# A change to a kernel

A Trainium2 kernel in raw Bass. Each change is traced through the code before it is run; then its result is given, and at the end why.

## The inputs

From the reference program:

~~~python
kernel_name = 'mk_macaron_d1_jaxref_r8_a7ddfe'
_drawn_inputs = setup_inputs
def setup_inputs(seed: int=0):
    np.random.seed(seed)
    _w = jnp.asarray
    def _L0_attn_setup():
        import jax, jax.numpy as jnp
        import numpy as np
        H = 32
        DN = 128
        DR = 64
        DV = 128
        DQ = DN + DR
        HID = 512
        NEG_INF = -1e+30
        key = jax.random.key(seed)
        k0, k1, k2, k3 = jax.random.split(key, 4)
        B, S = (4, 128)
        hidden_states = jax.random.normal(k0, (B, S, HID), dtype=jnp.float32)
        wq = jax.random.normal(k1, (HID, H * DQ), dtype=jnp.float32) * 0.02
        wkv = jax.random.normal(k2, (HID, H * (DN + DV) + DR), dtype=jnp.float32) * 0.02
        wo = jax.random.normal(k3, (H * DV, HID), dtype=jnp.float32) * 0.02
        return {'hidden_states': hidden_states, 'wq': wq, 'wkv': wkv, 'wo': wo}
    _L0_attn_in = _L0_attn_setup()
    def _L0_ffn_setup():
        import jax, jax.numpy as jnp
        import numpy as np
        BATCH, SEQ, D = (2, 256, 512)
        K, TOPK, RANK = (64, 16, 16)
        ALPHA = 32.0
        SCALING = ALPHA / RANK
        key = jax.random.key(seed)
        k1, k2, k3, k4 = jax.random.split(key, 4)
        x = jax.random.normal(k1, (BATCH, SEQ, D), dtype=jnp.float32)
        A = jax.random.normal(k2, (K, RANK, D), dtype=jnp.float32) * 0.02
        B = jax.random.normal(k3, (K, D, RANK), dtype=jnp.float32) * 0.02
        Wr = jax.random.normal(k4, (K, D), dtype=jnp.float32) * 0.02
        return {'x': x, 'A': A, 'B': B, 'Wr': Wr}
    _L0_ffn_in = _L0_ffn_setup()
    _d = {'L0_attn_hidden_states': _L0_attn_in['hidden_states'], 'L0_attn_wq': _L0_attn_in['wq'], 'L0_attn_wkv': _L0_attn_in['wkv'], 'L0_attn_wo': _L0_attn_in['wo'], 'L0_ffn_A': _L0_ffn_in['A'], 'L0_ffn_B': _L0_ffn_in['B'], 'L0_ffn_Wr': _L0_ffn_in['Wr']}
    _x0 = _d['L0_attn_hidden_states']
    _d['L0_attn_hidden_states'] = jax.random.normal(jax.random.fold_in(jax.random.key(seed), 1), (4, 256, 512), dtype=_x0.dtype)
    del _x0
    return _d
def setup_inputs(seed=0):
    import zlib
    import numpy as np
    out = dict(_drawn_inputs(seed))
    spreads = {}
    factors = {'L0_attn_wq': 4.189, 'L0_ffn_A': 2.73, 'L0_ffn_Wr': 2.896}
    for name, (base, spread) in spreads.items():
        noise = np.random.default_rng([zlib.crc32(name.encode()), seed]).standard_normal(out[name].shape)
        drawn = base * np.exp(spread * noise) if base else spread * noise
        out[name] = jnp.asarray(drawn.astype(out[name].dtype))
    for name, factor in factors.items():
        out[name] = (out[name] * factor).astype(out[name].dtype)
    return out
~~~

## The kernel

This version passes the check below. Parts that the changes do not touch are left out, as marked.

~~~python
from contextlib import ExitStack
import concourse.bass as bass
from concourse import mybir
F32 = mybir.dt.float32
F32R = mybir.dt.float32r
ALU = mybir.AluOpType
ACT = mybir.ActivationFunctionType
P = 128
D = 512
KD = D // P
TOKENS = 1024
NT = TOKENS // P
SEQ = 256
HALF = TOKENS // 2
TH = NT // 2
HEADS = 32
DH = 128
PAIRS = HEADS // 2
EXPERTS = 64
RANK = 16
TOPK = 16
KR = EXPERTS * RANK
NR = KR // P
UPW = EXPERTS + KR
WARM = 10
DC = 4
CHUNKS = ((0, 384), (384, 768), (768, UPW))
FIRST = ((0, 384), (384, UPW))
HEAD = (0, 1, 1, 0)
B11, B21, B12, B22, T1, T2, T3, N4 = range(8)
S3, A11, A12, A22, S1, S2, S4 = range(7)
A21 = S3
# ... lines 33 to 35 left out
V_WEIGHT = (A11, A12, S2, S3, A22, S1, S4)
V_TOKEN = (B11, B21, T2, T3, N4, T1, B22)
V_ACC = (0, 2, 5, 6)
# ... lines 39 to 45 stand in the diff
KEPT = (B22, B11, B21, T3, T1, T2, N4)
OG = PAIRS // 2
OGROUPS = 7 * OG
# ... lines 49 to 54 stand in the diff
TAKEN = -3.0e38
BIG = 3.0e38
def build_macaron(nc, x_in, up_w, down_w, wqk, wv, wo, out):
    ctx = ExitStack()
    with ctx:
        base = 2048
        where = {}
        def place(name, shape, dtype, at=None):
            nonlocal base
            size = 4
            for n in shape[1:]:
                size *= n
            off = base if at is None else at
            if at is None:
                base += -(-size // 32) * 32
            where[name] = off
            return nc.alloc_sbuf_tensor_at(name, shape, dtype, offset=off)
        x = place("x", [P, NT, D], F32)
# ... lines 73 to 78 left out
        ring0 = place("ring0", [P, 2, 2, D], F32R)
        stage = {g: place(f"stage_w{g}", [P, 7, 2 * DH], F32) for g in "qk"}
        upT_hi = place("upT_hi", [P, KD, UPW], F32R)
        upT_lo = place("upT_lo", [P, KD, UPW], F32R)
        downT_hi = place("downT_hi", [P, NR, D], F32R)
        downT_lo = place("downT_lo", [P, NR, D], F32R)
        v = place("v", [P, 2, 2, 2, 2 * DH], F32R)
        v_raw = place("v_raw", [P, 2, 2, 2 * DH], F32)
        s1 = place("s1", [P, HALF], F32)
        s2 = place("s2", [P, HALF], F32)
        s7 = {g: place(f"s7{g}", [P, HALF], F32) for g in "qk"}
        xa = place("xa", [P, D], F32)
# ... lines 91 to 110 left out
        at = where["upT_hi"]
# ... lines 112 to 117 left out
        at = where["downT_hi"]
# ... lines 119 to 126 left out
        hT_hi = place("hT_hi", [P, NR, P], F32R, at=where["v"])
        hT_lo = place("hT_lo", [P, NR, P], F32R, at=where["v"] + 4 * NR * P)
        hg = place("hg", [P, KR], F32, at=where["v_raw"])
        xT_hi = place("xT_hi", [P, KD, P], F32R, at=where["s7q"])
        xT_lo = place("xT_lo", [P, KD, P], F32R, at=where["s7k"])
        xn = place("xn", [P, D], F32, at=where["s2"])
        xT1_hi = place("xT1_hi", [P, KD, P], F32R, at=where["s1"])
        xT1_lo = place("xT1_lo", [P, KD, P], F32R, at=where["xa"])
        stage_v = [place("stage_v0", [P, 7, 2, D], F32, at=where["wq_hi"]),
                   place("stage_v1", [P, 7, 2, D], F32, at=where["upT_hi"] + 16 * D)]
        ring = [ring0, place("ring1", [P, 2, 2, D], F32R, at=where["upT_hi"])]
        at = where["upT_hi"] + 16 * D + 56 * D
        ring.append(place("ring2", [P, 2, 2, D], F32R, at=at))
        vs2 = place("vs2", [P, TH, D], F32, at=at + 16 * D)
        vs17 = place("vs17", [P, TH, D], F32, at=where["s1"])
        out_hl = [place("out_hl0", [P, 2, 2, 2, 2 * DH], F32R, at=at + 32 * D),
                  place("out_hl1", [P, 2, 2, 2, 2 * DH], F32R, at=where["v"])]
        out_raw = [place("out_raw0", [P, 2, 2, 2 * DH], F32, at=at + 48 * D),
                   place("out_raw1", [P, 2, 2, 2 * DH], F32, at=where["v_raw"])]
        keep_v = nc.dram_tensor("keep_v", [PAIRS, 2, 2, P, 2 * 2 * DH], F32, kind="Internal").ap()
        keep_vraw = nc.dram_tensor("keep_vraw", [PAIRS, 2, 2, P, 2 * DH], F32, kind="Internal").ap()
        half1_raw = place("half1_raw", [P, 2, 2, HALF], F32, at=where["xc_lo"] + 4 * 2 * HALF * B12)
        comb_raw = place("comb_raw", [P, 4, 2, HALF], F32, at=where["xc_lo"] + 4 * 2 * HALF * T1)
# ... lines 150 to 158 stand in the diff
        for i, a in enumerate((early, at, at + slot, at + 3 * slot)):
            o_hi.append(place(f"o_hi{i}", [P, 2, HALF], F32R, at=a))
            o_lo.append(place(f"o_lo{i}", [P, 2, HALF], F32R, at=a + slot // 2))
            o_raw.append(place(f"o_raw{i}", [P, 2, HALF], F32, at=a + slot // 2))
        for i, a in enumerate((at + 4 * slot, at + 5 * slot, at + 2 * slot)):
            ow_hi.append(place(f"ow_hi{i}", [P, 4, 2 * P], F32R, at=a))
            ow_lo.append(place(f"ow_lo{i}", [P, 4, 2 * P], F32R, at=a + slot // 2))
            ow_raw.append(place(f"ow_raw{i}", [P, 4, 2 * P], F32, at=a + slot // 2))
        csum = [place("csum0", [P, HALF], F32, at=at + 6 * slot), place("csum1", [P, HALF], F32, at=where["xa"])]
        os17 = place("os17", [P, 2, HALF], F32, at=where["v"])
        os2 = place("os2", [P, 2, HALF], F32, at=where["v"] + 8 * HALF)
        keep_o = {b: nc.dram_tensor(f"keep_o{b}", [PAIRS, P, HALF], F32, kind="Internal").ap() for b in KEPT}
# ... lines 171 to 174 left out
        downT2_hi = place("downT2_hi", [P, NR, D], F32R, at=where["xc_hi"])
        downT2_lo = place("downT2_lo", [P, NR, D], F32R, at=where["xc_hi"] + 4 * NR * D)
        keep_up = [nc.dram_tensor(f"keep_up{i}", [P, KD * UPW], F32, kind="Internal").ap() for i in range(2)]
        keep_down = [nc.dram_tensor(f"keep_down{i}", [P, NR * D], F32, kind="Internal").ap() for i in range(2)]
# ... lines 179 to 185 left out
        names = """x0_loaded x1_loaded xr_loaded up0_loaded up1_loaded up2_loaded up3_loaded
# ... lines 187 to 194 left out
            kept upagain_loaded downagain_loaded comb_step comb_hi comb_split
# ... lines 196 to 199 left out
            qx_ready kx_ready qy_ready ky_ready q_snap k_snap q_sum k_sum
            scores_ready smax_ready exp_done rinv_ready p_ready pT_ready pT_hi_done pT_split
            q_hi_done q_split q22_split k_hi_done k_split k22_split
# ... lines 203 to 209 stand in the diff
        down_loaded = [s[f"down{c}_loaded"] for c in range(DC)]
        def down_chunk(tensor, c):
            return tensor[:, c * NR // DC:(c + 1) * NR // DC, :].rearrange("p k n -> p (k n)")
        def wait_alone(eng, sem, value):
            if not isinstance(value, int):
                value = eng.to_reg(value)
                eng.wait_ge(s["half_ready"], 1)
            eng.wait_ge(sem, value)
        def mm3(dst, a_hi, a_lo, b_hi, b_lo, first, last, onto=False):
            nc.tensor.matmul(dst, a_hi, b_lo, start=first, stop=False, skip_group_check=onto)
            nc.tensor.matmul(dst, a_lo, b_hi, start=False, stop=False, skip_group_check=onto)
            return nc.tensor.matmul(dst, a_hi, b_hi, start=False, stop=last, skip_group_check=onto)
# ... lines 222 to 226 left out
        def pe_ffn_up_first(pe):
            pe.wait_ge(s["xT_split"], 1)
            for k in range(KD):
                if k == KD - 1:
                    pe_ffn_transpose(pe, 1)
                for c, (a, b) in enumerate(CHUNKS):
# ... lines 233 to 236 left out
                    last = mm3(ub[c][:, 0:b - a], xT_hi[:, k, :], xT_lo[:, k, :],
                               upT_hi[:, k, a:b], upT_lo[:, k, a:b], k == 0, k == KD - 1)
                    if k == KD - 1:
                        last.then_inc(s["up_ready"], 1)
        def pe_ffn_up(pe, n, entry=False):
            pe.wait_ge(s["xT_split"], n + 1)
            for c, (a, b) in enumerate(CHUNKS):
# ... lines 244 to 268 left out
        def pe_ffn_down(pe, n, dst=fb, first=False, last_tile=False, again=False):
# ... lines 270 to 292 left out
        def pe_m1(pe, g, p):
# ... lines 294 to 296 left out
            product(g, acc[g], A11, B11, False).then_inc(s[f"{g}x_ready"], 1)
        def pe_m2(pe, g, p):
# ... lines 299 to 302 left out
            product(g, yz, A12, B21, False).then_inc(s[f"{g}y_ready"], 1)
        def pe_m6(pe, g, p):
            pe.wait_ge(s[f"{g}_snap"], 3 * p + 1)
            product(g, acc[g], S2, T2, True).then_inc(s[f"{g}x_ready"], 1)
        def pe_m7(pe, g, p, free=None):
# ... lines 308 to 311 left out
            product(g, yz, S3, T3, False).then_inc(s[f"{g}y_ready"], 1)
        def pe_m4(pe, g, p):
            pe.wait_ge(s[f"{g}_snap"], 3 * p + 3)
            product(g, yz, A22, N4, True).then_inc(s[f"{g}y_ready"], 1)
        def pe_m5(pe, g, p):
            pe.wait_ge(s[f"{g}_snap"], 3 * p + 2)
            product(g, acc[g], S1, T1, True).then_inc(s[f"{g}x_ready"], 1)
        def pe_m3(pe, g, p):
            pe.wait_ge(s[f"w{g}_split"], 2 * p + 2)
            pe.wait_ge(s[f"{g}_sum"], 3 * p + 3)
            product(g, acc[g], S4, B22, True).then_inc(s[f"{g}x_ready"], 1)
# ... lines 323 to 334 left out
        def pe_v(pe, g, i, c):
# ... lines 336 to 363 left out
            cols = slice(c * P, (c + 1) * P)
# ... lines 365 to 372 left out
        def pe_o(pe, m, c):
            i, g = divmod(m, OG)
            if c == 0:
                if m % 2 == 0:
                    pe.wait_ge(s["wo_split"], m // 2 + 1)
                pe.wait_ge(s["o_split"], m + 1)
                if g == 0:
                    if i == 0:
                        pe.wait_ge(s["k_split"], 3 * PAIRS)
                    elif i == 1:
                        pe.wait_ge(s["pT_split"], 8 * PAIRS)
# ... lines 384 to 396 left out
            for a in range(2):
                cols = slice(a * P, (a + 1) * P)
# ... lines 399 to 402 left out
        def pe_back(pe, r):
            if r == 0:
                pe.wait_ge(s["av_copied"], 4 * PAIRS)
            else:
                pe.wait_ge(s["ct_added"], r)
            if r % 2 == 0:
                if r < 6:
                    pe.wait_ge(s["o_sum"], r + 2)
                else:
                    pe.wait_ge(s["o_c12"], 2)
            for k in range(2):
                t = 2 * (r % 2) + k
                for a in range(2):
                    last = nc.tensor.transpose(ct[:, (2 * k + a) * P:(2 * k + a + 1) * P],
                                               csum[a][:, t * P:(t + 1) * P], ident[:])
            last.then_inc(s["ct_ready"], 1)
        def pe_scores(pe, p, j):
# ... lines 420 to 425 left out
            for b in range(2):
                nc.tensor.matmul(sp[b][:, 0:P], raw["q"][:, j, b * P:(b + 1) * P],
                                 raw["k"][:, j, b * P:(b + 1) * P], start=True, stop=True)
                mm3(sp[b][:, P:3 * P], hi["q"][:, j, b * P:(b + 1) * P],
                    lo_t["q"][:, j, b * P:(b + 1) * P], hi["k"][:, j, b * SEQ:(b + 1) * SEQ],
                    lo_t["k"][:, j, b * SEQ:(b + 1) * SEQ], True, True).then_inc(s["scores_ready"], 1)
# ... lines 432 to 439 left out
        def pe_attend(pe, p, j):
# ... lines 441 to 448 left out
            cols = slice(head * DH, (head + 1) * DH)
# ... lines 450 to 517 left out
        def act_att_transposed_half1(act, t, src=lb):
            cols = slice((t - TH) * P, (t - TH + 1) * P)
# ... lines 520 to 522 left out
            act_copy(xc_hi[:, B12:B22 + 1, :, cols].rearrange("p i k t -> p (i k) t"),
                     src[:, :].rearrange("p (k t) -> p k t", k=KD)).then_inc(s["xaT_hi_done"], 1)
        def act_combined(act, t):
            cols = slice((t - TH) * P, (t - TH + 1) * P)
            act.wait_ge(s["comb_step"], 6 * (t - TH + 1))
            act_copy(xc_hi[:, T1:N4 + 1, :, cols].rearrange("p i k t -> p (i k) t"),
                     comb_raw[:, :, :, cols].rearrange("p i k t -> p (i k) t")).then_inc(s["comb_hi"], 1)
# ... lines 530 to 544 left out
        def act_rounded(g, i, src):
            act_copy(raw[g][:, i, :].rearrange("p (b t) -> p b t", b=2), first_blocks(src))
            act_copy(unit_tile(hi, g, i), to_split(src, g)).then_inc(s[f"{g}_hi_done"], 1)
        def act_snap1(act, g, p):
# ... lines 549 to 553 left out
            act_copy(s1[:, :], acc[g][:, :]).then_inc(s[f"{g}_snap"], 1)
        def act_snap2(act, g, p):
# ... lines 556 to 560 left out
            act_copy(s2[:, :], acc[g][:, :]).then_inc(s[f"{g}_snap"], 1)
# ... lines 562 to 584 left out
        def wait_stored(eng, g, block, c):
            uses = 2 * g + block // 2
            if uses > 0:
                eng.wait_ge(s[f"stored{block % 2}_{c}"], 32 * uses)
        def act_v_weight(act, n):
# ... lines 590 to 597 left out
            if V_WEIGHT[i] in (S1, S2, S3, S4):
                act.wait_ge(s["v_weight_sum"], 4 * g + {S1: 1, S2: 2, S3: 3, S4: 4}[V_WEIGHT[i]])
            act_copy(ring[n % SLOTS][:, 0, :, :], stage_v[min(g, 1)][:, V_WEIGHT[i], :, :]).then_inc(s["v_weight_hi"], 1)
        def act_v_snap(act, g, i, c):
            name, dst = {0: ("v_snap1", vs17), 2: ("v_snap2", vs2), 3: ("v_snap7", vs17)}[i]
# ... lines 603 to 609 left out
            act_copy(dst[:, c, :], v_bank(i, c)[:, :]).then_inc(s[name], 1)
# ... lines 611 to 716 left out
                    act_c21(act, "k", p + 1)
                else:
                    act_c12(act, "k", p + 1)
# ... lines 720 to 749 stand in the diff
            act_copy(o_hi[n][:, :, :].rearrange("p c n -> p (c n)"),
                     o_raw[n][:, :, :].rearrange("p c n -> p (c n)")).then_inc(s["o_hi_s"], 1)
        def act_o_snap(act, name, dst, i):
            act.wait_ge(s["o_used"], OG * (i + 1))
            for a in range(2):
                act_copy(dst[:, a, :], (oacc if i in O_ACC else oyz)[a][:, :]).then_inc(s[name], 1)
        def act_output(act):
            for m in range(7, OGROUPS):
# ... lines 758 to 768 left out
            act.wait_ge(s["o_used"], OGROUPS)
            for a in range(2):
                act_copy(csum[a][:, :], oacc[a][:, :]).then_inc(s["o_c12"], 1)
        def lo(dst, src, hi):
            return nc.vector.tensor_tensor(dst, src, hi.bitcast(F32), ALU.subtract)
        def dve_stats(dve, n, which, src):
            stats, var = (s["stats_a"], s["var_a"]) if which == 0 else (s["stats_b"], s["var_b"])
            nc.vector.bn_stats(st[which][:, :], src).then_inc(stats, 1)
            wait_alone(dve, stats, n + 1)
            nc.vector.bn_aggr(mv[which][:, :], st[which][:, :]).then_inc(var, 1)
        def dve_normalise(dve, n, which, src):
            dst, root, done = ((xn, s["rstd_a"], s["xn_ready"]) if which == 0
                               else (xa, s["rstd_b"], s["xa_ready"]))
            dve.wait_ge(root, n + 1)
            nc.vector.tensor_scalar(dst[:, :], src, mv[which][:, 0:1], rstd[which][:, :],
                                    ALU.subtract, ALU.mult).then_inc(done, 1)
        def dve_ffn_transposed(dve, n, xT_hi=xT_hi, xT_lo=xT_lo):
            dve.wait_ge(s["xT_hi_done"], n + 1)
            lo(xT_lo[:, :, :].rearrange("p k t -> p (k t)"), tb[:, :],
# ... lines 788 to 793 left out
        def dve_att_transposed_half1(dve, t):
            h = t - TH
            cols = slice(h * P, (h + 1) * P)
# ... lines 797 to 802 left out
            nc.vector.tensor_tensor(t1, b12, f32(xc_hi, B11), ALU.subtract).then_inc(s["comb_step"], 1)
            nc.vector.tensor_tensor(t3, b22, b12, ALU.subtract).then_inc(s["comb_step"], 1)
            dve.wait_ge(s["comb_step"], n + 1)
            nc.vector.tensor_tensor(t1, t1, f32(xc_lo, B11), ALU.subtract).then_inc(s["comb_step"], 1)
            dve.wait_ge(s["comb_step"], n + 3)
            nc.vector.tensor_tensor(t2, b22, t1, ALU.subtract).then_inc(s["comb_step"], 1)
            dve.wait_ge(s["comb_step"], n + 4)
            nc.vector.tensor_tensor(n4, f32(xc_hi, B21), t2, ALU.subtract).then_inc(s["comb_step"], 1)
            lo(xc_lo[:, B12:B22 + 1, :, cols].rearrange("p i k t -> p (i k) t"),
               half1_raw[:, :, :, cols].rearrange("p i k t -> p (i k) t"),
               xc_hi[:, B12:B22 + 1, :, cols].rearrange("p i k t -> p (i k) t")).then_inc(s["xaT_split"], 1)
            dve.wait_ge(s["comb_step"], n + 5)
            nc.vector.tensor_tensor(n4, n4, f32(xc_lo, B21), ALU.add).then_inc(s["comb_step"], 1)
        def dve_combined(dve, t):
            cols = slice((t - TH) * P, (t - TH + 1) * P)
            dve.wait_ge(s["comb_hi"], t - TH + 1)
            lo(xc_lo[:, T1:N4 + 1, :, cols].rearrange("p i k t -> p (i k) t"),
               comb_raw[:, :, :, cols].rearrange("p i k t -> p (i k) t"),
               xc_hi[:, T1:N4 + 1, :, cols].rearrange("p i k t -> p (i k) t")).then_inc(s["comb_split"], 1)
# ... lines 822 to 855 left out
        def dve_combine(dve, n, row, src=fb):
            dve.wait_ge(s["down_ready"], n + 1)
            dve.wait_ge(s["ginv_ready"], n + 1)
            nc.vector.scalar_tensor_tensor(row, src[:, :], ginv[:, :], row,
                                           ALU.mult, ALU.add).then_inc(s["combined"], 1)
# ... lines 861 to 864 left out
        def dve_softmax_max(dve, u, j):
            sp = sps[j % 2]
            for b in range(2):
                wait_alone(dve, s["scores_ready"], 2 * u + b + 1)
# ... lines 869 to 884 left out
        def dve_low(dve, g, p, i, src):
            dve.wait_ge(s[f"{g}_hi_done"], 4 * p + i + 1)
            lo(unit_tile(lo_t, g, i), to_split(src, g), unit_tile(hi, g, i)).then_inc(s[f"{g}_split"], 1)
        def dve_c11_sum(dve, g, p):
            dve.wait_ge(s[f"{g}y_ready"], 3 * p + 1)
            wait_alone(dve, s[f"{g}_snap"], 3 * p + 1)
            nc.vector.tensor_tensor(yz[:, :], yz[:, :], s1[:, :], ALU.add).then_inc(s[f"{g}_sum"], 1)
# ... lines 892 to 894 left out
        def dve_c21_sum(dve, g, p):
            dve.wait_ge(s[f"{g}y_ready"], 3 * p + 3)
            wait_alone(dve, s[f"{g}_snap"], 3 * p + 2)
            nc.vector.tensor_tensor(yz[:, :], yz[:, :], s2[:, :], ALU.add).then_inc(s[f"{g}_sum"], 1)
# ... lines 899 to 901 left out
        def dve_c22(dve, g, p):
            dve.wait_ge(s[f"{g}x_ready"], 4 * p + 3)
            wait_alone(dve, s[f"{g}_snap"], 3 * p + 3)
            nc.vector.tensor_tensor(s7[g][:, :], acc[g][:, :], s7[g][:, :], ALU.add).then_inc(s[f"{g}_sum"], 1)
        def dve_c12(dve, g, p):
            dve_low(dve, g, p, 3, acc[g][:, :])
        def dve_v_sum(dve, g, block, c):
# ... lines 909 to 913 left out
            if c % 2 == 0:
                dst = v_src(block, c)
            else:
                wait_stored(dve, g, block, c)
                dst = out_plain(block, c)
            nc.vector.tensor_tensor(dst, a, b, ALU.add).then_inc(s["v_sum"], 1)
        def dve_v_low(dve, g, block, c):
            dve.wait_ge(s["v_hi_done"], low_count(g, block, c))
            lo(out_high(block, c, 1), v_src(block, c), out_high(block, c, 0)).then_inc(s["v_low"], 1)
# ... lines 923 to 936 left out
        def dve_prob_transposed(dve, u, j):
            sp = sps[j % 2]
            for b in range(2):
                dve.wait_ge(s["pT_hi_done"], 2 * u + b + 1)
                lo(pT_lo[:, b, :], sp[b][:, 0:2 * P], pT_hi[:, b, :]).then_inc(s["pT_split"], 1)
# ... lines 942 to 981 left out
                elif j == 3:
                    dve_c12(dve, "k", p + 1)
# ... lines 984 to 1005 stand in the diff
            dve.wait_ge(s[("o_snap1", "o_snap7", "o_snap2")[block]], 2)
            if block > 0:
                dve.wait_ge(s["ct_ready"], 2 * block)
            for a in range(2):
                nc.vector.tensor_tensor(csum[a][:, :], (oacc if i in O_ACC else oyz)[a][:, :],
                                        (os2 if block == 2 else os17)[:, a, :], ALU.add).then_inc(s["o_sum"], 1)
        def dve_back(dve, r):
            t = (4, 0, 4, 0)[r // 2] + 2 * (r % 2)
            cols = slice(0, 2 * P) if r // 2 in (0, 3) else slice(2 * P, D)
            dve.wait_ge(s["ct_ready"], r + 1)
            nc.vector.tensor_tensor(x[:, t:t + 2, cols], ct[:, :].rearrange("p (t n) -> p t n", t=2),
# ... lines 1017 to 1036 stand in the diff
                    dve_o_weight(dve, m // 2)
                dve_o_tokens(dve, m)
            dve_ffn_transposed(dve, NT)
        def pool_rstd(pool, n, which):
# ... lines 1041 to 1043 left out
            nc.gpsimd.tensor_scalar(ve[which][:, :], mv[which][:, 1:2], EPS, 1.0, ALU.add,
# ... lines 1045 to 1048 left out
        def pool_split(pool, hi, lo_, raw, hi_done, hi_count, done):
            nc.gpsimd.tensor_copy(hi, raw).then_inc(hi_done, 1)
            pool.wait_ge(hi_done, hi_count)
            nc.gpsimd.tensor_tensor(lo_, raw, hi.bitcast(F32), ALU.subtract).then_inc(done, 1)
# ... lines 1053 to 1058 left out
        def pool_t3(pool, p):
            pool_att(pool, p, T3, "comb_t3", B22, B12, ALU.subtract, (("av_copied", 4 * p + 2),))
        def pool_t1_t2(pool, p):
            pool_att(pool, p, T1, "comb_t1", B12, B11, ALU.subtract, (("av_copied", 4 * p + 3),))
            pool_att(pool, p, T2, "comb_t2", T3, B11, ALU.add, (("comb_t3", p + 1),))
        def pool_n4(pool, p):
            pool_att(pool, p, N4, "comb_n4", B21, T2, ALU.subtract, (("av_copied", 4 * p + 4), ("comb_t2", p + 1)))
        def pool_w_operands(pool, g, p):
            pool.wait_ge(s[f"w{g}_loaded"], 16 * (p + 1))
            n, t = 4 * p, stage[g]
            def add(out, a, b, op, after):
# ... lines 1070 to 1072 left out
            add(S1, A21, A22, ALU.add, 0)
# ... lines 1074 to 1076 left out
        def pool_w_split(pool, g, p, part):
# ... lines 1078 to 1082 left out
            if not isinstance(p, int) or p > 0:
                wait_alone(pool, s[f"{g}x_ready"], 4 * p - 1 + part)
# ... lines 1085 to 1088 left out
        V_SUMS = ((S1, A21, A22, ALU.add, 0), (S2, S1, A11, ALU.subtract, 1),
                  (S3, A11, A21, ALU.subtract, 0), (S4, A12, S2, ALU.subtract, 2))
        def pool_v_sum(pool, g, n, slices=1):
            t = stage_v[min(g, 1)]
            dst, a, b, op, after = V_SUMS[n]
# ... lines 1094 to 1163 left out
        def pool_c22(pool, g, p):
            pool.wait_ge(s[f"{g}_hi_done"], 4 * p + 3)
            nc.gpsimd.tensor_tensor(unit_tile(lo_t, g, 2), to_split(s7[g][:, :], g),
                                    unit_tile(hi, g, 2).bitcast(F32), ALU.subtract).then_inc(s[f"{g}22_split"], 1)
        def pool_pair(pool, p, first=False, last_w=False, final=False):
# ... lines 1169 to 1181 left out
                pool_n4(pool, p)
                return
            pool_c22(pool, "q", p + 1)
# ... lines 1185 to 1199 stand in the diff
                          att_tile(op)).then_inc(s[f"kept_o{op}"], 16)
        def load_tokens(sp_, m):
            i, g = divmod(m, OG)
            op, n = O_TOKEN[i], m % O_SLOTS
            if m >= O_SLOTS:
                sp_.wait_ge(s["o_used"], m - O_SLOTS + 1)
            elif m == 1:
                sp_.wait_ge(s["kx_ready"], 4 * PAIRS)
            last = g == OG - 1
            sp_.wait_ge(s[f"kept_o{op}"], 16 * min(2 * g + 2, LAST))
            count = 1 if last else 2
            sp_.dma_start(o_raw[n][:, 0:count, :],
                          keep_o[op][2 * g:2 * g + count, :, :].rearrange("c p n -> p c n")).then_inc(s[f"o_loaded{n}"], 16)
            if last:
                sem, value = {B22: ("av_copied", 4 * LAST + 1), B11: ("av_copied", 4 * LAST + 3),
                              B21: ("av_copied", 4 * PAIRS), T3: ("comb_t3", PAIRS), T1: ("comb_t1", PAIRS),
                              T2: ("comb_t2", PAIRS), N4: ("comb_n4", PAIRS)}[op]
                sp_.wait_ge(s[sem], value)
                sp_.dma_start(o_raw[n][:, 1, :], att_tile(op)).then_inc(s[f"o_loaded{n}"], 16)
        def load_wo_first(sp_, k):
# ... lines 1220 to 1227 stand in the diff
                              keep_v[bass.ds(p, 1), half, b, :, :].rearrange("o p n -> (o p) n")).then_inc(s[f"v{half}_loaded"], 16)
                sp_.dma_start(v_raw[:, half, b, :],
                              keep_vraw[bass.ds(p, 1), half, b, :, :].rearrange("o p n -> (o p) n")).then_inc(s[f"v{half}_loaded"], 16)
# ... lines 1231 to 1233 left out
        def store_v(sp_, g, block):
            row, half = V_BLOCKS[block]
            for c in range(TH):
# ... lines 1237 to 1242 left out
                for h in range(2):
                    pair = 4 * g + 2 * row + h
                    if c % 2 == 0:
                        dst, src = keep_v[pair, half, c // 2], out_hl[block % 2][:, c // 2, h, :, :].rearrange("p l n -> p (l n)").bitcast(F32)
                    else:
                        dst, src = keep_vraw[pair, half, c // 2], out_raw[block % 2][:, c // 2, h, :]
                    sp_.dma_start(dst, src).then_inc(s[f"stored{block % 2}_{c}"], 16)
# ... lines 1250 to 1252 left out
        def load_pair(sp_, p, first=False, last=0, final=False):
# ... lines 1254 to 1275 left out
        def _(sync):
# ... lines 1277 to 1287 left out
            for i, t in enumerate((upT_hi, upT_lo)):
                sync.dma_start(keep_up[i], t[:, :, :].rearrange("p k n -> p (k n)").bitcast(F32)).then_inc(s["kept"], 16)
            sync.wait_ge(s["down_split"], DC)
            for i, t in enumerate((downT_hi, downT_lo)):
                sync.dma_start(keep_down[i], t[:, :, :].rearrange("p k n -> p (k n)").bitcast(F32)).then_inc(s["kept"], 16)
# ... lines 1293 to 1317 left out
            with sync.Fori(1, PAIRS - 3) as p:
                load_pair(sync, p)
            load_pair(sync, PAIRS - 3, last=1)
            load_tokens(sync, 0)
# ... lines 1322 to 1348 stand in the diff
            with sync.Fori(0, NT // 2) as t:
                sync.wait_ge(s["combined"], NT + NT // 2 + 1 + t)
                sync.dma_start(out[bass.ds(t, 1), :, :].rearrange("o p d -> (o p) d"), xt(t)).then_inc(s["out_stored"], 16)
            sync.wait_ge(s["out_stored"], 16 * NT)
        @block.gpsimd
        def _(pool):
# ... lines 1355 to 1369 left out
            for c in range(DC):
                pool.wait_ge(s["down_hi"], c + 1)
                nc.gpsimd.tensor_tensor(down_chunk(downT_lo, c), down_chunk(downT_raw, c),
                                        down_chunk(downT_hi, c).bitcast(F32),
                                        ALU.subtract).then_inc(s["down_split"], 1)
# ... lines 1375 to 1406 left out
            pool_pair(pool, 0, first=True)
            with pool.Fori(1, PAIRS - 2) as p:
# ... lines 1409 to 1415 stand in the diff
        def _(pe):
            pe.wait_ge(s["warm_zeroed"], 1)
# ... lines 1418 to 1427 left out
            pe_ffn_down(pe, 0, dst=ub[0], first=True)
# ... lines 1429 to 1452 left out
            pe_att_transpose(pe, NT - 1, dst=vyz[3])
# ... lines 1454 to 1483 left out
            pe_pair(pe, 0, first=True)
            with pe.Fori(1, PAIRS - 1) as p:
# ... lines 1486 to 1502 stand in the diff
            pe_back(pe, 7)
            pe_ffn_down(pe, NT, again=True)
# ... lines 1505 to 1513 left out
            pe_ffn_down(pe, 2 * NT - 1, dst=lb, last_tile=True, again=True)
        @block.scalar
        def _(act):
            act.wait_ge(up_loaded[0], 16)
            for part in range(2):
                a, b = FIRST[part]
                act_copy(upT_hi[:, 0, a:b], upT_raw[:, 0, a:b]).then_inc(s["up_hi"], 1)
                if part == 0:
                    act_ffn_transposed(act, 0)
            for k in range(1, KD):
                act.wait_ge(up_loaded[k], 16)
                act_copy(upT_hi[:, k, :], upT_raw[:, k, :]).then_inc(s["up_hi"], 1)
# ... lines 1526 to 1598 left out
        def _(dve):
# ... lines 1600 to 1602 left out
            for part, (a, b) in enumerate(FIRST):
                dve.wait_ge(s["up_hi"], part + 1)
                nc.vector.tensor_tensor(upT_lo[:, 0, a:b], upT_raw[:, 0, a:b], upT_hi[:, 0, a:b].bitcast(F32),
                                        ALU.subtract).then_inc(s["up_split"], 1)
                if part == 0:
                    dve_ffn_transposed(dve, 0)
            for k in range(1, KD):
                dve.wait_ge(s["up_hi"], k + 2)
                nc.vector.tensor_tensor(upT_lo[:, k, :], upT_raw[:, k, :], upT_hi[:, k, :].bitcast(F32),
                                        ALU.subtract).then_inc(s["up_split"], 1)
# ... lines 1613 to 1617 left out
            def step(t, n, att=True, last=False, early=False, stats=True, half1=False, combined=None, opening=False,
                     src=ub, down=fb, at=xt):
# ... lines 1620 to 1708 left out
def kernel(L0_attn_hidden_states, L0_attn_wq, L0_attn_wkv, L0_attn_wo, L0_ffn_A, L0_ffn_B, L0_ffn_Wr):
# ... lines 1710 to 1714 left out
    wq, wkv, wo = (np.asarray(v) for v in (L0_attn_wq, L0_attn_wkv, L0_attn_wo))
# ... lines 1716 to 1733 left out
~~~

## The check

Each version is built for the chip and then run in the instruction-level simulator with its race detector on. The run must end, and the outputs must be finite and agree with the reference within bounds. A version can fail by a data race, a semaphore race, a deadlock, NaN or inf, wrong values, a read of memory that it has not written, or a refusal by the build. The simulator fills memory that was never written with NaN and refuses most reads of bytes that still belong to an earlier tile.

## Change 1, to the kernel above

~~~diff
--- before.py
+++ after.py
@@ -39,7 +39,6 @@
 V_FIRST = (0, 1, 3)
 V_BLOCKS = ((0, 0), (1, 0), (1, 1), (0, 1))
 SLOTS = 3
-O_WEIGHT = (A11, A12, S2, S3, S1, A22, S4)
 O_TOKEN = (B11, B21, T2, T3, T1, N4, B22)
 O_ACC = (0, 2, 4, 6)
 O_FIRST = (0, 1, 3)
@@ -49,6 +48,10 @@
 O_SLOTS = 4
 W_SLOTS = 3
 LAST = PAIRS - 1
+WO_LOADS = {1: ("a11", 2), 2: ("a11", 3), 3: ("a11", 0), 4: ("a11", 1), 5: ("a12", 0), 6: ("a12", 1), 7: ("a21", 0),
+            8: ("a22", 0), 9: ("a12", 2), 10: ("a21", 1), 11: ("a22", 1), 12: ("a12", 3), 13: ("a21", 2),
+            14: ("a22", 2), 15: ("a21", 3), 16: ("a22", 3)}
+PIECES = tuple(WO_LOADS.values())
 EPS = 1e-5
 SCALE = float(128 + 64) ** -0.5
 MASKED = -1e30
@@ -150,9 +153,10 @@
         downT_raw = place("downT_raw", [P, NR, D], F32, at=where["xc_hi"] + 4 * 2 * HALF * T1)
         upT_raw = place("upT_raw", [P, KD, UPW], F32, at=where["xc_lo"] + 4 * 2 * HALF * B12)
         wo_raw = place("wo_raw", [P, 4, PAIRS, 2 * P], F32, at=where["xc_hi"])
-        wo_s1 = place("wo_s1", [P, PAIRS, 2 * P], F32, at=where["upT_hi"])
-        WO = {A11: wo_raw[:, 0, :, :], A21: wo_raw[:, 1, :, :], A12: wo_raw[:, 2, :, :], A22: wo_raw[:, 3, :, :],
-              S1: wo_s1[:, :, :], S2: wo_raw[:, 0, :, :], S4: wo_raw[:, 2, :, :]}
+        wo_s3 = place("wo_s3", [P, PAIRS, 2 * P], F32, at=where["upT_hi"])
+        WO = {"a11": wo_raw[:, 0, :, :], "a21": wo_raw[:, 1, :, :], "a12": wo_raw[:, 2, :, :], "a22": wo_raw[:, 3, :, :],
+              "s1": wo_raw[:, 1, :, :], "s2": wo_raw[:, 0, :, :], "s3": wo_s3[:, :, :], "s4": wo_raw[:, 2, :, :]}
+        O_OPERAND = ("a11", "a12", "s2", "s3", "s1", "a22", "s4")
         slot = 2 * 2 * P * 16
         at = where["wq_hi"]
         o_hi, o_lo, o_raw, ow_hi, ow_lo, ow_raw = [], [], [], [], [], []
@@ -203,7 +207,7 @@
             av_ready av_copied comb_t3 comb_t1 comb_t2 comb_n4
             kept_o0 kept_o1 kept_o2 kept_o3 kept_o4 kept_o5 kept_o6 kept_o7
             o_loaded0 o_loaded1 o_loaded2 o_loaded3 o_hi_s o_split o_used
-            wo_first0 wo_first1 wo_a11 wo_a21 wo_a22 wo_a12 wo_hi_s wo_split wo_s1_s wo_s3_s wo_s2_s wo_s4_s
+            wo_first0 wo_first1 wo_piece0 wo_piece1 wo_piece2 wo_piece3 wo_hi_s wo_split wo_s1_s wo_s3_s wo_s2_s wo_s4_s
             o_snap1 o_snap2 o_snap7 o_sum o_c12 ct_ready ct_added""".split()
         s = {n: ctx.enter_context(nc.semaphore(n)) for n in names}
         up_loaded = [s[f"up{k}_loaded"] for k in range(KD)]
@@ -720,30 +724,27 @@
         def o_weight_src(k):
             i, h = divmod(k, 4)
             if k < 2:
-                return ow_raw[k][:, :, :]
-            return (WO[O_WEIGHT[i]] if O_WEIGHT[i] != S3 else wo_raw[:, 1, :, :])[:, 4 * h:4 * h + 4, :]
+                return ow_raw[k][:, :, :].rearrange("p c n -> p (c n)")
+            return wo_rows(O_OPERAND[i], h)
+        def wait_piece(eng, name, h):
+            n = PIECES.index((name, h))
+            eng.wait_ge(s[f"wo_piece{n % 4}"], 16 * (n // 4 + 1))
+        def wo_rows(op, h):
+            return WO[op][:, 4 * h:4 * h + 4, :].rearrange("p c n -> p (c n)")
         def act_o_weight(act, k):
             i, h = divmod(k, 4)
             if k < 2:
                 act.wait_ge(s[f"wo_first{k}"], 16)
-            elif i == 0:
-                act.wait_ge(s["wo_a11"], 16)
-            elif i == 1:
-                act.wait_ge(s["wo_a12"], 16)
-            elif i == 2:
-                act.wait_ge(s["wo_s2_s"], h + 1)
-            elif i == 3:
-                act.wait_ge(s["wo_s3_s"], h + 1)
-            elif i == 4:
-                act.wait_ge(s["wo_s1_s"], h + 1)
-            elif i == 6:
-                act.wait_ge(s["wo_s4_s"], h + 1)
+            elif i in (0, 1, 5):
+                wait_piece(act, O_OPERAND[i], h)
+            else:
+                act.wait_ge(s[f"wo_{O_OPERAND[i]}_s"], h + 1)
             if k >= W_SLOTS:
                 act.wait_ge(s["o_used"], 2 * (k - W_SLOTS) + 2)
             elif k == 2:
                 act.wait_ge(s["kx_ready"], 4 * PAIRS)
             act_copy(ow_hi[k % W_SLOTS][:, :, :].rearrange("p c n -> p (c n)"),
-                     o_weight_src(k).rearrange("p c n -> p (c n)")).then_inc(s["wo_hi_s"], 1)
+                     o_weight_src(k)).then_inc(s["wo_hi_s"], 1)
         def act_o_tokens(act, m):
             act.wait_ge(s[f"o_loaded{m % O_SLOTS}"], o_loaded_count(m))
             n = m % O_SLOTS
@@ -984,22 +985,28 @@
         def dve_o_weight(dve, k):
             n = k % W_SLOTS
             dve.wait_ge(s["wo_hi_s"], k + 1)
-            lo(ow_lo[n][:, :, :].rearrange("p c n -> p (c n)"), o_weight_src(k).rearrange("p c n -> p (c n)"),
+            lo(ow_lo[n][:, :, :].rearrange("p c n -> p (c n)"), o_weight_src(k),
                ow_hi[n][:, :, :].rearrange("p c n -> p (c n)")).then_inc(s["wo_split"], 1)
         def dve_o_tokens(dve, m):
             n = m % O_SLOTS
             dve.wait_ge(s["o_hi_s"], m + 1)
             lo(o_lo[n][:, :, :].rearrange("p c n -> p (c n)"), o_raw[n][:, :, :].rearrange("p c n -> p (c n)"),
                o_hi[n][:, :, :].rearrange("p c n -> p (c n)")).then_inc(s["o_split"], 1)
-        def wo_rows(op, h):
-            t = wo_raw[:, 1, :, :] if op in (A21, S3) else WO[op]
-            return t[:, 4 * h:4 * h + 4, :].rearrange("p c n -> p (c n)")
+        def dve_o_s3(dve, h):
+            for a in ("a11", "a21"):
+                wait_piece(dve, a, h)
+            if h == 0:
+                dve.wait_ge(s["scores_ready"], 8 * PAIRS)
+            nc.vector.tensor_tensor(wo_rows("s3", h), wo_rows("a11", h), wo_rows("a21", h), ALU.subtract).then_inc(s["wo_s3_s"], 1)
         def dve_o_s2(dve, h):
             dve.wait_ge(s["wo_s3_s"], h + 1)
-            nc.vector.tensor_tensor(wo_rows(S2, h), wo_rows(S1, h), wo_rows(A11, h), ALU.subtract).then_inc(s["wo_s2_s"], 1)
+            wait_piece(dve, "a22", h)
+            nc.vector.tensor_tensor(wo_rows("s2", h), wo_rows("a22", h), wo_rows("s3", h), ALU.subtract).then_inc(s["wo_s2_s"], 1)
+        def dve_o_s1(dve, h):
+            nc.vector.tensor_tensor(wo_rows("s1", h), wo_rows("a21", h), wo_rows("a22", h), ALU.add).then_inc(s["wo_s1_s"], 1)
         def dve_o_s4(dve, h):
             dve.wait_ge(s["wo_s2_s"], h + 1)
-            nc.vector.tensor_tensor(wo_rows(S4, h), wo_rows(A12, h), wo_rows(S2, h), ALU.subtract).then_inc(s["wo_s4_s"], 1)
+            nc.vector.tensor_tensor(wo_rows("s4", h), wo_rows("a12", h), wo_rows("s2", h), ALU.subtract).then_inc(s["wo_s4_s"], 1)
         def dve_o_sum(dve, block):
             i = (1, 4, 5)[block]
             dve.wait_ge(s["o_used"], OG * (i + 1))
@@ -1017,20 +1024,24 @@
                                     x[:, t:t + 2, cols], ALU.add).then_inc(s["ct_added"], 1)
         def dve_output(dve):
             for m in range(7, OGROUPS):
-                if m in (9, 11, 13, 15):
-                    dve_o_s2(dve, (m - 9) // 2)
+                if m in (13, 15, 17, 20):
+                    dve_o_s3(dve, (13, 15, 17, 20).index(m))
+                elif m in (14, 16, 18, 21):
+                    dve_o_s2(dve, (14, 16, 18, 21).index(m))
                 elif m in (25, 27, 29, 31):
-                    dve_o_s4(dve, (m - 25) // 2)
+                    dve_o_s1(dve, (m - 25) // 2)
+                elif m in (33, 35, 37, 39):
+                    dve_o_s4(dve, (m - 33) // 2)
                 elif m in (19, 43, 51):
                     dve_o_sum(dve, {19: 0, 43: 1, 51: 2}[m])
-                elif m in (22, 24, 46, 48):
-                    dve_back(dve, {22: 0, 24: 1, 46: 2, 48: 3}[m])
-                elif m == 52:
+                elif m in (23, 24, 47, 48):
+                    dve_back(dve, {23: 0, 24: 1, 47: 2, 48: 3}[m])
+                elif m == 53:
                     dve_back(dve, 4)
-                elif m == 53:
+                elif m == 54:
                     dve.wait_ge(s["ct_added"], 5)
                     dve_stats(dve, NT, 0, xt2(0))
-                elif m == 54:
+                elif m == 55:
                     dve_normalise(dve, NT, 0, xt2(0))
                     dve_back(dve, 5)
                 if m % 2 == 0:
@@ -1185,15 +1196,6 @@
             if not last_w:
                 pool_w_split(pool, "q", p + 2, 1)
             pool_c22(pool, "k", p + 1)
-        def pool_wo_sums(pool):
-            pool.wait_ge(s["wo_a21"], 16)
-            pool.wait_ge(s["wo_a22"], 16)
-            pool.wait_ge(s["wo_a11"], 16)
-            pool.wait_ge(s["scores_ready"], 8 * PAIRS)
-            for h in range(4):
-                nc.gpsimd.tensor_tensor(wo_rows(S1, h), wo_rows(A21, h), wo_rows(A22, h), ALU.add).then_inc(s["wo_s1_s"], 1)
-                pool.wait_ge(s["wo_s1_s"], h + 1)
-                nc.gpsimd.tensor_tensor(wo_rows(S3, h), wo_rows(A11, h), wo_rows(A21, h), ALU.subtract).then_inc(s["wo_s3_s"], 1)
         def store_att(sp_, p, op, sem, count):
             sp_.wait_ge(s[sem], count)
             sp_.dma_start(keep_o[op][bass.ds(p, 1), :, :].rearrange("o p n -> (o p) n"),
@@ -1220,8 +1222,34 @@
             sp_.wait_ge(s["wq_split" if k == 0 else "wk_split"], 2 * PAIRS)
             sp_.dma_start(ow_raw[k][:, :, :].rearrange("p c n -> p (c n)"),
                           wo[0][:, k * 8 * P:(k + 1) * 8 * P]).then_inc(s[f"wo_first{k}"], 16)
-        def load_wo(sp_, n, name):
-            sp_.dma_start(wo_raw[:, n, :, :].rearrange("p c n -> p (c n)"), wo[n]).then_inc(s[name], 16)
+        def load_wo(sp_, name, h):
+            n = ("a11", "a21", "a12", "a22").index(name)
+            i = PIECES.index((name, h))
+            if i >= 4:
+                sp_.wait_ge(s[f"wo_piece{i % 4}"], 16 * (i // 4))
+            sp_.dma_start(wo_raw[:, n, 4 * h:4 * h + 4, :].rearrange("p c n -> p (c n)"),
+                          wo[n][:, h * 8 * P:(h + 1) * 8 * P]).then_inc(s[f"wo_piece{i % 4}"], 16)
+        def load_beside(sp_, m):
+            if m in WO_LOADS:
+                load_wo(sp_, *WO_LOADS[m])
+            if 20 <= m < 28:
+                k, a = divmod(m - 20, 2)
+                load_again(sp_, upT_lo[:, k, :], keep_up[1][:, k * UPW:(k + 1) * UPW], "upagain_loaded", a)
+            elif 32 <= m < 40 or 48 <= m < 56:
+                i, k = (0, m - 32) if m < 40 else (1, m - 48)
+                if m == 32:
+                    sp_.wait_ge(s["wo_s4_s"], 1)
+                load_again(sp_, (downT2_hi, downT2_lo)[i][:, k, :], keep_down[i][:, k * D:(k + 1) * D], "downagain_loaded")
+            elif 40 <= m < 48:
+                if m == 40:
+                    sp_.wait_ge(s["wo_split"], 16)
+                k, a = divmod(m - 40, 2)
+                load_again(sp_, upT_hi[:, k, :], keep_up[0][:, k * UPW:(k + 1) * UPW], "upagain_loaded", a)
+        def load_again(sp_, dst, src, name, part=None):
+            if part is not None:
+                cols = slice(part * UPW // 2, (part + 1) * UPW // 2)
+                dst, src = dst[:, cols], src[:, cols]
+            sp_.dma_start(dst.bitcast(F32), src).then_inc(s[name], 16)
         def load_v(sp_, p, half):
             for b in range(2):
                 sp_.dma_start(v[:, half, b, :, :].rearrange("p l n -> p (l n)").bitcast(F32),
@@ -1322,27 +1350,13 @@
             load_wo_first(sync, 0)
             load_pair(sync, PAIRS - 2, last=2)
             load_wo_first(sync, 1)
-            load_tokens(sync, 1)
-            load_wo(sync, 0, "wo_a11")
-            load_tokens(sync, 2)
-            load_tokens(sync, 3)
+            for m in range(1, 4):
+                load_tokens(sync, m)
+                load_beside(sync, m)
             load_pair(sync, LAST, final=True)
-            load_wo(sync, 1, "wo_a21")
-            load_wo(sync, 3, "wo_a22")
-            for m in range(4, 7):
+            for m in range(4, OGROUPS):
                 load_tokens(sync, m)
-            load_wo(sync, 2, "wo_a12")
-            for m in range(7, OGROUPS):
-                load_tokens(sync, m)
-                if m == 4 * OG:
-                    sync.wait_ge(s["wo_split"], 16)
-                    sync.wait_ge(s["wo_s4_s"], 4)
-                    for i, t in enumerate((downT2_hi, downT2_lo)):
-                        sync.dma_start(t[:, :, :].rearrange("p k n -> p (k n)").bitcast(F32), keep_down[i]).then_inc(s["downagain_loaded"], 16)
-                elif m == 5 * OG:
-                    sync.wait_ge(s["wo_split"], 20)
-                    for i, t in enumerate((upT_hi, upT_lo)):
-                        sync.dma_start(t[:, :, :].rearrange("p k n -> p (k n)").bitcast(F32), keep_up[i]).then_inc(s["upagain_loaded"], 16)
+                load_beside(sync, m)
             with sync.Fori(0, NT // 2) as t:
                 sync.wait_ge(s["combined"], NT + 1 + t)
                 sync.dma_start(out[bass.ds(t + NT // 2, 1), :, :].rearrange("o p d -> (o p) d"), xt(t + NT // 2)).then_inc(s["out_stored"], 16)
@@ -1409,7 +1423,6 @@
                 pool_pair(pool, p)
             pool_pair(pool, PAIRS - 2, last_w=True)
             pool_pair(pool, LAST, final=True)
-            pool_wo_sums(pool)
             with pool.Fori(0, NT) as t:
                 pool_rstd(pool, t + NT, 0)
         @block.tensor
@@ -1486,17 +1499,17 @@
                 pe_pair(pe, p)
             pe_pair(pe, LAST, final=True)
             for m in range(7, OGROUPS):
-                if m in (18, 20, 42, 44, 49, 51):
-                    pe_back(pe, {18: 0, 20: 1, 42: 2, 44: 3, 49: 4, 51: 5}[m])
-                elif m == 54:
+                if m in (19, 21, 43, 45, 50, 52):
+                    pe_back(pe, {19: 0, 21: 1, 43: 2, 45: 3, 50: 4, 52: 5}[m])
+                elif m == 55:
                     pe_ffn_transpose(pe, NT)
                 pe_o(pe, m, 0)
                 pe_o(pe, m, 1)
-            pe.wait_ge(s["upagain_loaded"], 32)
+            pe.wait_ge(s["upagain_loaded"], 16 * 16)
             pe_ffn_up(pe, NT, entry=True)
             pe_ffn_transpose(pe, NT + 1)
             pe_back(pe, 6)
-            pe.wait_ge(s["downagain_loaded"], 32)
+            pe.wait_ge(s["downagain_loaded"], 16 * 16)
             pe_ffn_gated_transpose(pe, NT)
             pe_ffn_up(pe, NT + 1)
             pe_ffn_transpose(pe, NT + 2)
~~~

### Trace

1. Hunks in order.
 - Constants: `O_WEIGHT` goes. `WO_LOADS` schedules 16 quarter loads of wo at m = 1..16, and `PIECES` lists them.
 - Placement: `wo_s1` at upT_hi becomes `wo_s3`, same 16 KiB. s1 now lies over a21, s2 over a11, s4 over a12.
 - Semaphores: `wo_a11..wo_a12` become `wo_piece0..3`.
 - ACT: `o_weight_src`, `wait_piece`, `wo_rows`, and new waits in `act_o_weight`.
 - DVE: `dve_o_s3`, `dve_o_s2`, `dve_o_s1`, `dve_o_s4`, with a new m schedule in `dve_output`.
 - Pool: `pool_wo_sums` and its call go.
 - Sync: `load_wo` by quarter, `load_beside`, `load_again`; the two bulk reloads go.
 - PE: `pe_back` one step later, and reload waits of `16 * 16`.

2. Piece semaphores. PIECES index 0 is ("a11", 2) and index 2 is ("a11", 0); index 6 is ("a21", 0), 7 is ("a22", 0), 15 is ("a22", 3). Can two loads in flight share a semaphore? `if i >= 4: sp_.wait_ge(s[f"wo_piece{i % 4}"], 16 * (i // 4))` makes index 6 (semaphore 2) wait for 16, so index 2 has fully landed first. The reader of index 6 waits for 32. The Trainium skill's page on DMA asks for exactly this: only the full count means landed, and two DMAs in flight on one semaphore confuse it. Closed by that `if`.

3. Destination of the pieces. The first, at m = 1, follows `load_tokens(sync, 1)`, which waits `kx_ready` at `4 * PAIRS`. wo_raw is 4 x 16 x 256 x 4 = 65536 bytes from xc_hi, over the projection operands. Is a projection still reading them? The last k product carries that count, and the tensor-engine page states that matmuls complete in program order. The body of `pe_pair` is left out, so its product order is not shown; the guard is unchanged from the loads it replaces.

4. The s3 to s2 to s1 chain.
 - Algebra: S2 = A21 + A22 - A11 = A22 - S3, with S3 = A11 - A21, matches the new operands.
 - s3(0) runs at DVE m = 13 and needs a21,0, issued at sync m = 7 after `o_used` >= 4. s3(3) at m = 20 needs a21,3, issued at m = 15 after `o_used` >= 12.
 - a22,h is issued at m = 8, 11, 14, 16 and used by s2 at 14, 16, 18, 21. PE can reach each required `o_used` before the blocked DVE step, so no cycle forms.
 - s2 overwrites a11 at m = 14 at the earliest. ACT reads a11 for k = 2, 3, and `dve_o_weight` for those k has waited on `wo_hi_s` earlier on DVE. s3's read of a11,h is covered by `dve.wait_ge(s["wo_s3_s"], h + 1)`.
 - s1 overwrites a21 in place from m = 25, after s2(3) at m = 21 has waited for s3(3).

5. wo_s3 against old contents of upT_hi. `if h == 0: dve.wait_ge(s["scores_ready"], 8 * PAIRS)` stands before the first write, covering all 16 x 8 score increments. The placements in lines 112 to 117 are left out. Operands feeding those score matmuls are released by this count.

6. ACT readiness. k = 8 (m = 16) needs s2(0), made at m = 14; k = 9 at m = 18 needs s2(1), made at 16; k = 10 at m = 20 needs s2(2), made at 18; k = 11 at m = 22 needs s2(3), made at 21. k = 12 needs s3, finished by m = 20. k = 16 at m = 32 needs s1, made from m = 25. k = 24 at m = 48 needs s4, finished at m = 39. No producer follows its consumer on DVE.

7. Reload of upT_lo at m = 20..27. There are eight DMAs of 544 columns. `load_tokens(20)` has waited `o_used` >= 17, and PE increments past 7 follow `pe_pair(pe, LAST, final=True)`. Score operands lying there were read earlier on PE. wo_s3 takes 16384 bytes of upT_hi's 4 x 1088 x 4 = 17408, so it does not reach upT_lo.

8. Reload of downT2_hi at m = 32..39. downT2_hi starts at xc_hi, as does `wo_raw[:, 0]`, which now holds s2. Chunk k is 512 x 4 = 2048 bytes, so k = 2 covers bytes 4096 to 6143. `wo_rows("s2", h)` is 4 x 256 x 4 = 4096 bytes, so s2(1) is 4096 to 8191. Who still reads s2? `wo_rows("s4", h) = a12 - s2` does, with s4(h) at DVE m = 33, 35, 37, 39.
 - First trip: m = 32 has `sp_.wait_ge(s["wo_s4_s"], 1)`, so s4(0) has finished. Chunks 0 and 1 lie in s2(0) and are safe. No deadlock: token tile 32 was issued before the wait, and DVE reaches s4(0) before it needs tile 33.
 - m = 34: is chunk 2 ordered after s4(1)? The nearest waits on sync are the earlier `wo_s4_s` >= 1 and, in `load_tokens(34)`, `o_used` >= 34 - 4 + 1 = 31 and a `kept_o` count. None of them implies `wo_s4_s` >= 2.

9. Could DVE nevertheless always be past s4(1)? DVE does `dve_o_tokens(dve, 34)` before its m = 35 step, and that waits `o_hi_s` >= 35. ACT increments that only after tile 34's `o_loaded2`. Sync issues tile 34's load and, with no wait between, chunk 2. Thus s4(1) must come after tile 34 has landed, while the overwriting DMA is already launched. It cannot have run beforehand. Nothing orders the DVE read of s2(1) at bytes 4096 to 8191 with the DMA writes of chunks 2 and 3.

10. Later chunks repeat it: k = 4 at m = 36 overwrites s2(2), read by s4(2) at DVE m = 37; k = 6 at m = 38 overwrites s2(3), read at m = 39. The only count ever awaited here is 1, whereas the removed reload waited `wo_s4_s` >= 4.

11. Remaining places.
 - downT2_lo at m = 48..55 covers s1 (over a21). Its last weight use is k = 19 at m = 38, and `o_used` >= 45 from `load_tokens(48)` is past its split.
 - upT_hi at m = 40 waits `wo_split` >= 16, which closes the s3 reads for k = 12..15.
 - Each reload name counts 16 DMAs, matching `16 * 16` = 256.
 - The `pe_back` and `dve_back` schedules move together: PE 19 follows DVE's sum at 19, and DVE's `dve_back` waits at 23. The sum before PE's step 19 needs only tiles below 16, so it does not wait on PE's later work.

12. Forecast: the unordered pair is the sync DMA into downT2_hi chunk 2 at m = 34 and the DVE read of s2(1) at m = 35, certain on every schedule. Wrong s4 values would be its consequence, but the race detector should meet the conflicting access first. No earlier deadlock or semaphore race was found.

Verdict before the run: it fails with a data race (chance of passing: 4 in 100).

### Result

The version failed with a data race.

~~~text
RaceCondition: Single-core race (core 0)
READ(wo_raw_128) without proper synchronization with prior op WRITE(downT2_hi_155) that updates downagain_loaded to 48, but this READ only waited on downagain_loaded >= 32. The prior op is SDMA packets on HWDGE queue of SP (qSPDynamicHW) engines 0,1,2,3,4,5,6,7,8,9,10,11,12,13,14,15 (#479 on engine 0).
Prior Instruction I-747 :  SP DMACopy out=[dt.float32@downT2_hi_155_set+1024:[[4096, 128], [1, 512]]] in=[dt.float32@keep_down0_set+1024:[[4096, 128], [1, 512]]] queue=qSPDynamicHW mode=Copy oob_is_err=True cce_op=AluOpType.bypass single_packet=False ant_dge_precooked=True  update:S[downagain_loaded]+=16
Current Instruction I-6927 : DVE TensorTensor wait:S[wo_s2_s]>=2 out=[dt.float32@wo_raw_128_set+9216:[[16384, 128], [1, 1024]]] in=[dt.float32@wo_raw_128_set+9216:[[16384, 128], [1, 1024]], dt.float32@wo_raw_128_set+1024:[[16384, 128], [1, 1024]]] op=AluOpType.subtract  update:S[wo_s4_s]++1
~~~

## Trying a fix

Step 9 found it: the DMA at `downT2_hi` +1024 is chunk 2 (m = 34); the DVE read at `wo_raw` +1024 is s2(1), inside s4(1). Chunks 2h and 2h + 1 need `wo_s4_s` >= h + 1, so step 10's later chunks need the repair too.

~~~diff
--- before.py
+++ after.py
@@ -1238,6 +1238,6 @@
             elif 32 <= m < 40 or 48 <= m < 56:
                 i, k = (0, m - 32) if m < 40 else (1, m - 48)
-                if m == 32:
-                    sp_.wait_ge(s["wo_s4_s"], 1)
+                if m < 40 and m % 2 == 0:
+                    sp_.wait_ge(s["wo_s4_s"], (m - 30) // 2)
                 load_again(sp_, (downT2_hi, downT2_lo)[i][:, k, :], keep_down[i][:, k * D:(k + 1) * D], "downagain_loaded")
             elif 40 <= m < 48:
~~~

The waits become 1, 2, 3, 4 at m = 32, 34, 36, 38, each before the first chunk over that s2 quarter. The new risk is deadlock, but tile m is issued before its wait, and s4 at DVE step m + 1 precedes that step's token tile, so only tiles up to m are needed. What remains is a hidden fault, such as the left-out ACT schedule against the normalisation moved to m = 54 and 55. Chance of passing: 86 in 100.

The patched version passed the check.

The run confirms that one wait per pair of chunks closes the race, and that no fault behind it fails the check; the patched version was not run on a chip. The patch cures the fault, and each awaited count is the one that its s2 quarter needs. Since sync issues in program order, the token loads for m = 35, 37 and 39 now also follow the waits for s4(1), s4(2) and s4(3); the load for m = 33 already followed the one for s4(0) before the patch. No other printed place shows the slip.

## Why change 1 failed

The deciding rule is that a DMA that overwrites reused memory must be ordered after every reader of the bytes it takes, and a wait for a count covers only the steps it counts and what is ordered before them. Before the change the bulk reload of both down operands followed waits for `wo_split` 16 and `wo_s4_s` 4, so all four s4 steps had read s2.

A chip could give wrong values too: the Trainium skill's page on DMA has any semaphore wait happen on the issuing sequencer before dispatch, and no wait there covers s4(1), so s4 can subtract down-projection weights from a12.

The trace in hindsight. The trace's forecast was right, and steps 8 and 9 decided it. One overstatement in step 9: "It cannot have run beforehand", with the DMA "already launched". The code orders s4(1) after tile 34's landing, not after chunk 2's issue; the two are simply unordered, which suffices.

Step 11's "move together" is also loose: every `pe_back` in that loop moves one step, but `dve_back` 1 and 3 stay at m = 24 and 48; this does not touch the fault.

Steps 3, 5 and 7 rested partly on left-out lines, the `pe_pair` body and the score placements. The patched version keeps the piece semaphores, the s3, s2, s1, s4 schedule and every reload at its step, and passes, which settles those doubts for the simulator only.

To carry over. When one bulk reload over reused memory is split into per-step chunks, check for each chunk that it is ordered after every reader of the bytes that chunk overwrites; here a count of 1 before the first chunk covered only chunks 0 and 1 of the eight.
